# A change to a kernel

A Trainium2 kernel in raw Bass. Each change is traced through the code before it is run; then its result is given, and at the end why.

## The inputs

From the reference program:

~~~python
kernel_name = 'mk_lm_tower_d1_tok_ids1024_r4_56763c'
~~~

The reference program's inputs, by name, type and shape:

~~~text
x: int32 [8, 1024]
L0_tok_emb0: float32 [12500, 256]
L0_tok_emb1: float32 [12500, 64]
L0_tok_emb2: float32 [20000, 16]
L0_tok_emb3: float32 [5000, 4]
L0_tok_proj0: float32 [256, 256]
L0_tok_proj1: float32 [256, 64]
L0_tok_proj2: float32 [256, 16]
L0_tok_proj3: float32 [256, 4]
L0_attn_Wk: float32 [256, 256]
L0_attn_bk: float32 [256]
L0_attn_Wv: float32 [256, 256]
L0_attn_bv: float32 [256]
L0_attn_Wq: float32 [256, 256]
L0_attn_bq: float32 [256]
L0_attn_Wkp: float32 [256, 256]
L0_attn_bkp: float32 [256]
L0_attn_Wqp: float32 [256, 256]
L0_attn_bqp: float32 [256]
L0_attn_phase_scale: float32 [256]
L0_attn_ln_g: float32 [256]
L0_attn_ln_b: float32 [256]
L0_attn_Wo: float32 [256, 256]
L0_attn_bo: float32 [256]
L0_ffn_centroids: float32 [8, 256]
L0_ffn_ln_g: float32 [256]
L0_ffn_ln_b: float32 [256]
L0_ffn_w1: float32 [8, 256, 1024]
L0_ffn_b1: float32 [8, 1024]
L0_ffn_w2: float32 [8, 1024, 256]
L0_ffn_b2: float32 [8, 256]
~~~

## The kernel

This version passes the check below. Parts that the changes do not touch are left out, as marked.

~~~python
from collections import namedtuple
from contextlib import ExitStack
import math
import concourse.bass as bass
from concourse import mybir
F32 = mybir.dt.float32
BF16 = mybir.dt.bfloat16
I32 = mybir.dt.int32
F32R = mybir.dt.float32r
U32 = mybir.dt.uint32
ALU = mybir.AluOpType
ACT = mybir.ActivationFunctionType
AX = mybir.AxisListType
P = 128
D = 256
KC = D // P
SUBS = 4
MT = SUBS * P
CHUNK = 64
EPS = 1e-5
ROW = D + 4
NE = 8
CE = NE + D
STEPS = 11
BIG = -3.0e38
def tower(nc, t):
    T = t["tok"].shape[0] * t["tok"].shape[1]
    NT = T // P
    NM = T // MT
    V, W = t["table"].shape
    E, _, F = t["w1"].shape
    C = T // E
    FC = F // P
    CT_ = C // P
    WCH = [(a, min(P, W - a)) for a in range(0, W, P)]
    assert C % MT == 0 and C // MT == 2 and W <= 3 * P and E == NE
    h1_rows = nc.dram_tensor("h1_rows", (T, ROW), F32, kind="Internal").ap()
    ctx = ExitStack()
    with ctx:
        def sb(name, shape, dt=F32):
            return ctx.enter_context(nc.sbuf_tensor(name, shape, dt))
        def sem(name):
            return ctx.enter_context(nc.semaphore(name))
        banks = [ctx.enter_context(nc.psum_tensor(f"bank{i}", [P, 512], F32)) for i in range(8)]
# ... lines 45 to 67 left out
        BK, BV, BQ, BKP, BQP, PS, LG, LB, FG, FB, BO = range(11)
# ... lines 69 to 125 left out
        def sba(name, shape, dt=F32):
            return phase.enter_context(nc.sbuf_tensor(name, shape, dt))
# ... lines 128 to 168 left out
        onehot = sb("onehot", [P, P, NT], BF16)
        names = """tok_loaded proj_loaded wts_loaded consts vec_loaded prep_act prep_dve prep_pe row_ready
            eT_psum eT_ready h0_psum h0_stats h0_meanvar h0_steps h0_scales h0_plus xhat_ready r1_ready
            xT_psum xhi_ready xlo_ready kqv_psum tanh_done turn_whole turn_frac turn_abs sin_ready cos_ready
# ... lines 173 to 178 left out
        S = namedtuple("Sems", names)(*[sem(n) for n in names])
# ... lines 180 to 185 left out
        SCALED = len(WCH)
        GAINED = SCALED + KC
        CENTRED = GAINED + KC + 1
        SCORED = CENTRED + len(WCH) + KC + 1 + KC
        MIXED = SCORED + KC + 2
        FOLDED = MIXED + 1 + 2 * KC + 4 * KC + 2 * KC
        constants = [0]
        def run(stage, m, *which):
            if 0 <= m < NM:
                stage(m, *which)
        def experts(eng, step):
            for e in range(E):
                step(e, e // 2, e % 2, e < E - 1, e < E - 2)
        def wait_after(eng, s, v):
            if not isinstance(v, int) or v > 0:
                eng.wait_ge(s, v)
        @block.sync
        def _(sp):
# ... lines 204 to 212 left out
            def load_expert(e, b):
                sp.dma_start(w1s[:, b, :, :], t["w1"][e].rearrange("(k p) f -> p k f", p=P)).then_inc(w_loaded[b], 16)
                sp.dma_start(w2s[:, b, :, :], t["w2"][e].rearrange("(k p) f -> p k f", p=P)).then_inc(w_loaded[b], 16)
                sp.dma_start(b1s[:, b, :], t["b1"][e]).then_inc(w_loaded[b], 16)
                sp.dma_start(b2s[:, b, :], t["b2"][e].partition_broadcast(P)).then_inc(w_loaded[b], 16)
# ... lines 218 to 220 left out
            def store(m):
                dst = h1_rows[m * MT:(m + 1) * MT, :].rearrange("(s p) c -> p s c", p=P)
                sp.wait_ge(S.row_scales, m + 1)
                sp.dma_start(dst, hrow[:, m % 2, :, NE:NE + ROW]).then_inc(h_stored[m % 2], 16)
            for m in range(NM):
                store(m)
            for e in range(2, E):
# ... lines 228 to 233 left out
        def _(pl):
            def const(ins):
                constants[0] += 1
                ins.then_inc(S.consts, 1)
                return constants[0]
# ... lines 239 to 263 left out
            const(pl.memset(resets[:, 0:2 * MT:CHUNK], 0.0))
            def gather_rows(m, s):
                wait_after(pl, S.eT_psum, SUBS * (m - 2) + s + 1)
                pl.indirect_dma_start(erow[:, m % 2, s, 0:W], None, t["table"],
                                      bass.IndirectOffsetOnAxis(ap=row_of[:, m * SUBS + s:m * SUBS + s + 1], axis=0)
                                      ).then_inc(e_rows[m % 2][s], 16)
            def pw(out, in_):
                k = in_.shape[1]
                return pl.tensor_tensor(out, in_, neg_half[:, 0:k], ALU.pow)
            def embed_scales(m, pair):
                a = slice(2 * pair, 2 * pair + 2)
                g = slice(m * SUBS + 2 * pair, m * SUBS + 2 * pair + 2)
                pl.wait_ge(S.h0_meanvar, SUBS * m + 2 * pair + 2)
                base = [0]
                def link(ins):
                    _link(pl, S.h0_steps, 6 * m + 3 * pair, base, ins)
                link(pl.tensor_tensor(sc_e[:, 0, a], mv_e[:, a, 1], eps[:, 0:2], ALU.add))
                pl.tensor_tensor(sc_e[:, 2, a], mv_e[:, a, 0], minus1[:, 0:2], ALU.mult).then_inc(S.h0_steps, 1)
                base[0] += 1
                link(pw(sc_e[:, 1, a], sc_e[:, 0, a]))
                pl.tensor_tensor(shift[:, g], sc_e[:, 2, a], sc_e[:, 1, a], ALU.mult).then_inc(S.h0_scales, 1)
            def embed_plus(m, pair):
                a = slice(2 * pair, 2 * pair + 2)
                pl.tensor_tensor(sc_e[:, 3, a], sc_e[:, 1, a], plus1[:, 0:2], ALU.add).then_inc(S.h0_plus, 1)
            def retrieved_scale(m):
                pl.wait_ge(S.r_meanvar, SUBS * (m + 1))
                base = [0]
                _link(pl, S.r_steps, m, base,
                      pl.tensor_tensor(sc_r[:, m % 2, 0, :], mv_r[:, m % 2, :, 1], eps_r[:, :], ALU.add))
                pw(sc_r[:, m % 2, 1, :], sc_r[:, m % 2, 0, :]).then_inc(S.r_scale, 1)
            def row_scalars(m):
                pl.wait_ge(S.h1_meanvar, SUBS * (m + 1))
                base = [0]
                b = m % 2
                mean, var = mv_h[:, b, :, 0], mv_h[:, b, :, 1]
                both = hrow[:, b, :, CE:CE + 4:2]
                s_, nms, rs, last = (hrow[:, b, :, CE + n] for n in range(4))
                nm, nmrs = (nm_h[:, n, :] for n in range(2))
                def link(ins):
                    _link(pl, S.row_steps, 5 * m, base, ins)
                def count(ins):
                    ins.then_inc(S.row_steps, 1)
                    base[0] += 1
                count(pl.tensor_scalar(sc_h[:, :, 0], var, 1.0 + EPS, EPS * EPS, ALU.mult, ALU.add))
                count(pl.tensor_scalar(sc_h[:, :, 1], var, 1.0, EPS, ALU.mult, ALU.add))
                link(pl.tensor_tensor(nm, mean, minus1[:, :], ALU.mult))
                link(pl.tensor_tensor(both, sc_h[:, :, :], neg_half[:, :].unsqueeze(2).broadcast_to([P, SUBS, 2]),
                                      ALU.pow))
                link(pl.tensor_tensor(nmrs, nm, rs, ALU.mult))
                pl.tensor_tensor(nms, nm, s_, ALU.mult)
                pl.tensor_tensor(rs, rs, plus1[:, :], ALU.add)
                pl.tensor_tensor(last, nmrs, shift[:, m * SUBS:(m + 1) * SUBS], ALU.add).then_inc(S.row_scales, 1)
            def save_scores(m):
                b = m % 2
                pl.wait_ge(S.row_scales, m + 1)
                pl.tensor_tensor(scaled[:, :, :], hrow[:, b, :, 0:NE],
                                 hrow[:, b, :, CE:CE + 1].broadcast_to([P, SUBS, E]), ALU.mult
                                 ).then_inc(S.score_step, 1)
                pl.wait_ge(S.score_step, m + 1)
                pl.tensor_tensor(scores[:, :, m * SUBS:(m + 1) * SUBS].rearrange("p e s -> p s e"), scaled[:, :, :],
                                 cent_b[:, :].unsqueeze(1).broadcast_to([P, SUBS, E]), ALU.add
                                 ).then_inc(S.scores_saved, 1)
            pl.wait_ge(S.row_ready, 4)
            for u in range(-3, NM + 3):
                run(embed_plus, u + 1, 0)
                run(gather_rows, u + 2, 3)
                run(gather_rows, u + 3, 0)
                run(gather_rows, u + 3, 1)
                run(embed_scales, u + 1, 1)
                run(embed_plus, u + 1, 1)
                run(save_scores, u - 3)
                run(retrieved_scale, u - 1)
                run(gather_rows, u + 3, 2)
                run(row_scalars, u - 2)
                run(embed_scales, u + 2, 0)
            def gather(b, lst):
                for s in range(SUBS):
                    which = bass.IndirectOffsetOnAxis(ap=lists[:, lst, b * SUBS + s:b * SUBS + s + 1], axis=0)
                    pl.indirect_dma_start(grow[:, b, s, :], None, h1_rows, which).then_inc(g_rows[b], 16)
            def scatter(k, b, lst):
                pl.wait_ge(S.final_done, SUBS * (k + 1))
                pl.sem_inc(S.pool_go, 1)
                for s in range(SUBS):
                    to = bass.IndirectOffsetOnAxis(ap=lists[:, lst, b * SUBS + s:b * SUBS + s + 1], axis=0)
                    pl.indirect_dma_start(t["out"], to, orow[:, b, s, :], None).then_inc(o_stored[b], 16)
            def low_w1(e, b, c):
                pl.wait_ge(S.w1hi_ready, 2 * e + c + 1)
                pl.tensor_tensor(w1lo[:, b, c, :], w1s[:, b, c, :], w1hi[:, b, c, :], ALU.subtract
                                 ).then_inc(S.w1lo_ready, 1)
            low_w1(0, 0, 0)
            low_w1(0, 0, 1)
            for b in range(2):
                pl.wait_ge(h_stored[b], 16 * (NM // 2))
            pl.wait_ge(S.list_ready, 1)
            gather(0, 0)
            def expert(e, half, b, more, more2):
                gather(1, b)
                if more:
                    low_w1(e + 1, 1 - b, 0)
                scatter(2 * e, 0, b)
                if more:
                    pl.wait_ge(S.list_ready, e + 2)
                    pl.sem_inc(S.pool_go, 1)
                    gather(0, 1 - b)
                    low_w1(e + 1, 1 - b, 1)
                scatter(2 * e + 1, 1, b)
            experts(pl, expert)
        @block.scalar
        def _(ac):
            ac.dma_start(vecs[:, :, :], t["vecs"]).then_inc(S.vec_loaded, 16)
            ac.dma_start(centT[:, :, :], t["centT"].rearrange("(k p) n -> p k n", p=P)).then_inc(S.vec_loaded, 16)
            ac.preload_act_table_set("silu_and_others")
            ac.wait_ge(S.consts, constants[0])
            ac.wait_ge(S.vec_loaded, 32)
            for dst, n in ((fb_bc, FB), (lnb_bc, LB), (bo_cols, BO)):
                for k in range(KC):
                    ac.activation(dst[:, k, :], ones[:, :], ACT.Copy, scale=vecs[:, n, k:k + 1]
                                  ).then_inc(S.prep_act, 1)
            def ev_eT(m, s):
                ac.wait_ge(S.eT_psum, SUBS * m + s + 1)
                wait_after(ac, S.h0_psum, SUBS * m + s - 1)
                nfull = 2 * P
                ac.activation(eT[:, s % 2, 0:nfull], banks[0][:, 0:nfull], ACT.Copy)
                ac.activation(eT[0:WCH[2][1], s % 2, nfull:nfull + P], banks[0][0:WCH[2][1], nfull:nfull + P],
                              ACT.Copy).then_inc(S.eT_ready, 1)
            def make_xhat(m, s):
                ac.wait_ge(S.h0_scales, 2 * m + s // 2 + 1)
                if s == 0:
                    wait_after(ac, S.xT_psum, 2 * (m - 1))
                ac.activation(xhat[:, m % 2, s, :], banks[2 + 4 * (s % 2)][:, NE:CE], ACT.Identity,
                              scale=sc_e[:, 1, s:s + 1], bias=shift[:, m * SUBS + s:m * SUBS + s + 1]
                              ).then_inc(S.xhat_ready, 1)
            def round_xT(m, k):
                ac.wait_ge(S.xT_psum, 2 * m + k + 1)
                if k == 0:
                    wait_after(ac, S.kqv_psum, 6 * m)
                ac.activation(xhi[:, k, :], banks[3 + k][:, :], ACT.Copy).then_inc(S.xhi_ready, 1)
            def tanhs(m, n):
                kq, c = n // 2, n % 2
                ac.wait_ge(S.kqv_psum, 6 * m + n + 1)
                wait_after(ac, S.turn_frac, 4 * (m - 1) + n + 1)
                ac.activation(tanh_[:, kq, c * MT:(c + 1) * MT], banks[(5, 3, 4, 5)[n]][:, :], ACT.Tanh,
                              bias=fbias[:, kq, c:c + 1]).then_inc(S.tanh_done, 1)
            def whole_turns(m, n):
                kq, c = n // 2, n % 2
                a = slice(c * MT, (c + 1) * MT)
                ac.wait_ge(S.tanh_done, 4 * m + n + 1)
                wait_after(ac, S.turn_frac, 4 * m + n - 1)
                ac.activation(turns[:, a], tanh_[:, kq, a], ACT.Copy, scale=turns_of[:, c:c + 1]
                              ).then_inc(S.turn_whole, 1)
            def sine(m, kq):
                if kq == 0:
                    wait_after(ac, S.bound_ready, 4 * m)
                else:
                    wait_after(ac, S.mi_sin, m)
                ac.wait_ge(S.turn_frac, 4 * m + 2 * kq + 2)
                ac.activation(sin_[:, kq, :], frac[:, kq, :], ACT.Sin, scale=2 * math.pi).then_inc(S.sin_ready, 1)
            def absolute(m, kq):
                ac.wait_ge(S.turn_frac, 4 * m + 2 * kq + 2)
                wait_after(ac, S.cos_ready, 2 * m + kq)
                ac.activation(fabs[:, :], frac[:, kq, :], ACT.Abs).then_inc(S.turn_abs, 1)
            def cosine(m, kq):
                if kq == 0:
                    wait_after(ac, S.bound_ready, 4 * m)
                else:
                    wait_after(ac, S.mr_cos, m)
                ac.wait_ge(S.turn_abs, 2 * m + kq + 1)
                ac.activation(cos_[:, kq, :], fabs[:, :], ACT.Sin, scale=-2 * math.pi,
                              bias=half_pi[:, 0:1]).then_inc(S.cos_ready, 1)
            for u in range(-1, NM + 4):
                run(round_xT, u - 1, 0)
                run(round_xT, u - 1, 1)
                run(cosine, u - 2, 1)
                run(ev_eT, u, 2)
                run(tanhs, u - 1, 0)
                run(ev_eT, u, 3)
                run(whole_turns, u - 1, 0)
                run(make_xhat, u, 0)
                run(tanhs, u - 1, 1)
                run(make_xhat, u, 1)
                run(tanhs, u - 1, 2)
                run(whole_turns, u - 1, 1)
                run(whole_turns, u - 1, 2)
                run(tanhs, u - 1, 3)
                run(sine, u - 1, 0)
                run(absolute, u - 1, 0)
                run(whole_turns, u - 1, 3)
                run(cosine, u - 1, 0)
                run(ev_eT, u + 1, 0)
                run(ev_eT, u + 1, 1)
                run(make_xhat, u, 2)
                run(sine, u - 1, 1)
                run(make_xhat, u, 3)
                run(absolute, u - 1, 1)
            ac.wait_ge(S.scores_saved, NM)
            ac.activation(place_of[:, :, :], iota_i[:, :].unsqueeze(2).broadcast_to([P, P, NT]), ACT.Copy
                          ).then_inc(S.place_of_ready, 1)
            def round_w1(half, b, c):
                if c == 0:
                    ac.wait_ge(w_loaded[b], 64 * (half + 1))
                ac.activation(w1hi[:, b, c, :], w1s[:, b, c, :], ACT.Copy).then_inc(S.w1hi_ready, 1)
            def normalise(k, kb, half):
                ac.wait_ge(g_rows[kb], 16 * SUBS * (half + 1))
                wait_after(ac, S.nbT_psum, 2 * k)
                for s in range(SUBS):
                    ac.activation(nb[:, s, :], grow[:, kb, s, 0:D], ACT.Identity, scale=grow[:, kb, s, D:D + 1],
                                  bias=grow[:, kb, s, D + 1:D + 2]).then_inc(S.nb_ready, 1)
            def evac_nbT(k, first):
                for c in range(KC):
                    ac.wait_ge(S.nbT_psum, 2 * k + c + 1)
                    if c == 0 and not first:
                        ac.wait_ge(S.nlo_ready, 2 * k)
                    ac.activation(nbT[:, c, :], banks[5 + c][:, :], ACT.Identity, scale=vecs[:, FG, c:c + 1],
                                  bias=vecs[:, FB, c:c + 1]).then_inc(S.nbT_ready, 1)
                for c in range(KC):
                    ac.wait_ge(S.nbT_ready, 2 * k + c + 1)
                    if c == 0 and not first:
                        ac.wait_ge(S.mm1_psum, FC * k)
                    ac.activation(nhi[:, c, :], nbT[:, c, :], ACT.Copy).then_inc(S.nhi_ready, 1)
            def gelus(k, b):
                for f in range(FC):
                    ac.wait_ge(S.mm1_psum, FC * k + f + 1)
                    ac.activation(hT[:, f, :], banks[f % 2][:, :], ACT.Gelu_apprx_tanh,
                                  bias=b1s[:, b, f:f + 1]).then_inc(S.gelu_done, 1)
            round_w1(0, 0, 0)
            round_w1(0, 0, 1)
            normalise(0, 0, 0)
            evac_nbT(0, True)
            def expert(e, half, b, more, more2):
                gelus(2 * e, b)
                if more:
                    round_w1(half + b, 1 - b, 0)
                normalise(2 * e + 1, 1, e)
                evac_nbT(2 * e + 1, False)
                gelus(2 * e + 1, b)
                if more:
                    round_w1(half + b, 1 - b, 1)
                    normalise(2 * e + 2, 0, e + 1)
                    evac_nbT(2 * e + 2, False)
            experts(ac, expert)
        @block.vector
        def _(ve):
            pc = [0]
            def prep(ins):
                pc[0] += 1
                ins.then_inc(S.prep_dve, 1)
                ve.wait_ge(S.prep_dve, pc[0])
            ve.wait_ge(S.tok_loaded, 16)
            rows = V - 1
            def rl(ins, n):
                ins.then_inc(S.row_ready, 1)
                ve.wait_ge(S.row_ready, n)
# ... lines 516 to 521 left out
            def scale_projection():
                ve.wait_ge(S.proj_loaded, 16 * (len(WCH) + 2))
                for k, (a, n) in enumerate(WCH):
                    prep(ve.tensor_scalar(proj[0:n, k, NE:CE], proj[0:n, k, NE:CE], math.sqrt(D), None, ALU.mult))
            def centre_centroids():
                ve.wait_ge(S.vec_loaded, 32)
                for k in range(KC):
                    prep(ve.tensor_scalar(gcent[:, k, :], centT[:, k, :], vecs[:, FG, k:k + 1], None, ALU.mult))
                ve.wait_ge(S.prep_pe, 1)
                for k in range(KC):
                    prep(ve.tensor_tensor(centp[:, k, :], gcent[:, k, :], banks[7][:, 0:E], ALU.subtract))
                prep(ve.tensor_copy(cent_b[:, :], banks[7][:, E:2 * E]))
            def score_columns():
                ve.wait_ge(S.prep_pe, 2)
                ve.wait_ge(S.wts_loaded, 16 * 7)
                for k, (a, n) in enumerate(WCH):
                    prep(ve.tensor_scalar(proj[0:n, k, 0:NE], banks[7][0:n, 32 + k * E:32 + (k + 1) * E], math.sqrt(D),
                                          None, ALU.mult))
                for k in range(KC):
                    prep(ve.tensor_copy(woT[:, k, 0:NE], banks[7][:, 64 + k * E:64 + (k + 1) * E]))
                prep(ve.tensor_copy(bo8[:, :], banks[7][:, 96:96 + E]))
                for k in range(KC):
                    prep(ve.tensor_scalar(gwo[:, k, :], woT[:, k, :], vecs[:, LG, k:k + 1], None, ALU.mult))
            def fold_mix():
                ve.wait_ge(S.prep_pe, 3)
                for k in range(KC):
                    prep(ve.tensor_tensor(wout[:, k, :], gwo[:, k, :], banks[4][:, 0:CE], ALU.subtract))
                prep(ve.tensor_tensor(crow[:, NE:CE], bo_bc[:, :], banks[5][:, NE:CE], ALU.add))
                prep(ve.tensor_tensor(crow[:, 0:NE], bo8[:, :], banks[5][:, 0:NE], ALU.add))
            def split_weights(n, source):
                for k in range(KC):
                    prep(ve.tensor_copy(whi[:, n, k, :], source(k)))
                    prep(ve.tensor_tensor(wlo[:, n, k, :], source(k), whi[:, n, k, :], ALU.subtract))
            def fold_keys():
                prep(ve.tensor_scalar(turns_of[:, :], vecs[:, PS, :], 1.0 / (2 * math.pi), None, ALU.mult))
                split_weights(2, lambda k: wv[:, k, :])
                ve.wait_ge(S.prep_pe, 4)
                split_weights(0, lambda k: banks[4][:, k * D:(k + 1) * D])
                ve.wait_ge(S.prep_pe, 5)
                split_weights(1, lambda k: banks[5][:, k * D:(k + 1) * D])
                for n in range(2):
                    for k in range(KC):
                        prep(ve.tensor_tensor(fbias[:, n, k:k + 1], banks[3][:, 2 * n + k:2 * n + k + 1],
                                              vecs[:, BKP + n, k:k + 1], ALU.add))
            def search_constants():
                prep(ve.tensor_copy(iota_b[:, :], iota_i[:, :]))
                prep(ve.tensor_copy(part_f[:, :], part_i[:, :]))
                prep(ve.tensor_copy(tile_f[:, :], iota_i[:, 0:NT]))
                prep(ve.tensor_copy(digits_f[:, :], digits_i[:, :]))
                for v in range(1, STEPS):
                    prep(ve.tensor_scalar(steps[:, v, :], digits_f[:, 0:7], float(1 << (30 - 3 * v)), None, ALU.mult))
                for n, bits in enumerate((1 << 30, 0, 1 << 30)):
                    if n != 1:
                        prep(ve.tensor_scalar(flips[:, n:n + 1], digits_f[:, 0:1], float(bits), None, ALU.mult))
                prep(ve.tensor_scalar(flips[:, 1:2].bitcast(I32), digits_f[:, 0:1], -float(1 << 30), None, ALU.mult))
                prep(ve.tensor_scalar(flips[:, 1:2].bitcast(I32), flips[:, 1:2].bitcast(I32), (1 << 31) - 1, None,
                                      ALU.bitwise_xor))
            def stats(m, pair, stat_sem, mv_sem, src, st, mv):
                for s in (2 * pair, 2 * pair + 1):
                    ve.bn_stats(st[:, s, :], src(s)).then_inc(stat_sem, 1)
                ve.wait_ge(stat_sem, SUBS * m + 2 * pair + 2)
                ve.sem_inc(S.dve_go, 1)
                for s in (2 * pair, 2 * pair + 1):
                    ve.bn_aggr(mv[:, s, :], st[:, s, :]).then_inc(mv_sem, 1)
            def embed_stats(m, pair):
                ve.wait_ge(S.h0_psum, SUBS * m + 2 * pair + 2)
                stats(m, pair, S.h0_stats, S.h0_meanvar, lambda s: banks[2 + 4 * (s % 2)][:, NE:CE], st_e, mv_e)
            def residual(m, s):
                ve.wait_ge(S.h0_plus, 2 * m + s // 2 + 1)
                ve.wait_ge(S.xhat_ready, SUBS * m + s + 1)
                wait_after(ve, S.h1_ready, SUBS * (m - 3) + s + 1)
                ve.scalar_tensor_tensor(r1[:, m % 3, s, :], banks[2 + 4 * (s % 2)][:, 0:CE], sc_e[:, 3, s:s + 1],
                                        crow[:, :], ALU.mult, ALU.add).then_inc(S.r1_ready, 1)
            def low_xT(m, k):
                ve.wait_ge(S.xhi_ready, 2 * m + k + 1)
                if k == 0:
                    wait_after(ve, S.kqv_psum, 6 * m)
                ve.tensor_tensor(xlo[:, k, :], banks[3 + k][:, :], xhi[:, k, :], ALU.subtract).then_inc(S.xlo_ready, 1)
            def fraction(m, n):
                kq, c = n // 2, n % 2
                a = slice(c * MT, (c + 1) * MT)
                wait_after(ve, S.sin_ready, 2 * (m - 1) + kq + 1)
                wait_after(ve, S.turn_abs, 2 * (m - 1) + kq + 1)
                ve.wait_ge(S.turn_whole, 4 * m + n + 1)
                ve.scalar_tensor_tensor(frac[:, kq, a], tanh_[:, kq, a], turns_of[:, c:c + 1], turns[:, a],
                                        ALU.mult, ALU.subtract).then_inc(S.turn_frac, 1)
            def bind(m, c, n):
                a = slice(c * MT, (c + 1) * MT)
                ve.wait_ge((S.cos_ready, S.sin_ready)[n], 2 * m + 1)
                ve.wait_ge(S.kqv_psum, 6 * m + 5 + c)
                ve.scalar_tensor_tensor(bound[:, n, a], banks[3 + c][:, :], vecs[:, BV, c:c + 1], (cos_, sin_)[n][:, 0, a],
                                        ALU.add, ALU.mult).then_inc(S.bound_ready, 1)
            def sum_chunks(m, n):
                ve.wait_ge(S.bound_ready, 4 * m + 3 + n)
                ve.tensor_tensor_scan(mem[:, n, :], resets[:, :], bound[:, n, :], 0.0, ALU.mult, ALU.add
                                      ).then_inc(S.mem_ready, 1)
            def real_part(m):
                ve.wait_ge(S.mem_ready, 2 * m + 1)
                ve.wait_ge(S.cos_ready, 2 * m + 2)
                wait_after(ve, S.retrieved, m)
                ve.tensor_tensor(part[:, 0, :], mem[:, 0, :], cos_[:, 1, :], ALU.mult).then_inc(S.mr_cos, 1)
            def imag_part(m):
                ve.wait_ge(S.mem_ready, 2 * m + 2)
                ve.wait_ge(S.sin_ready, 2 * m + 2)
                ve.tensor_tensor(part[:, 1, :], mem[:, 1, :], sin_[:, 1, :], ALU.mult).then_inc(S.mi_sin, 1)
            def retrieve(m):
                ve.wait_ge(S.mr_cos, m + 1)
                ve.wait_ge(S.mi_sin, m + 1)
                if m >= 2:
                    ve.wait_ge(S.wo_psum, SUBS * (m - 1))
                    ve.wait_ge(S.rT_psum, 2 * (m - 1))
                ve.tensor_tensor(ret[:, m % 2, :, :].rearrange("p k m -> p (k m)"), part[:, 0, :], part[:, 1, :], ALU.add
                                 ).then_inc(S.retrieved, 1)
            def retrieved_stats(m, pair):
                ve.wait_ge(S.rT_psum, 2 * m + pair + 1)
                stats(m, pair, S.r_stats, S.r_meanvar, lambda s: banks[1][:, (s % 2) * D:(s % 2 + 1) * D], st_r,
                      mv_r[:, m % 2])
            def mix_residual(m, s):
                ve.wait_ge(S.r_scale, m + 1)
                ve.wait_ge(S.r1_ready, SUBS * m + s + 1)
                if m >= 2:
                    ve.wait_ge(h_stored[m % 2], 16 * (m // 2))
                    ve.wait_ge(S.scores_saved, m - 1)
                ve.wait_ge(S.wo_psum, SUBS * m + s + 1)
                ve.scalar_tensor_tensor(hrow[:, m % 2, s, 0:CE], banks[7][:, 0:CE], sc_r[:, m % 2, 1, s:s + 1],
                                        r1[:, m % 3, s, :], ALU.mult, ALU.add).then_inc(S.h1_ready, 1)
            def mixed_stats(m, pair):
                ve.wait_ge(S.h1_ready, SUBS * m + 2 * pair + 2)
                stats(m, pair, S.h1_stats, S.h1_meanvar, lambda s: hrow[:, m % 2, s, NE:CE], st_h, mv_h[:, m % 2])
            scale_projection()
            centre_centroids()
            score_columns()
            fold_mix()
            for u in range(0, NM + 5):
                run(residual, u - 1, 2)
                run(bind, u - 2, 1, 0)
                run(mixed_stats, u - 4, 1)
                run(residual, u - 1, 3)
                run(bind, u - 2, 1, 1)
                run(sum_chunks, u - 2, 0)
                run(low_xT, u - 1, 0)
                run(low_xT, u - 1, 1)
                run(mix_residual, u - 3, 0)
                run(embed_stats, u, 0)
                run(sum_chunks, u - 2, 1)
                run(real_part, u - 2)
                run(imag_part, u - 2)
                run(residual, u, 0)
                run(mix_residual, u - 3, 1)
                run(retrieve, u - 2)
                run(fraction, u - 1, 0)
                run(residual, u, 1)
                run(fraction, u - 1, 1)
                run(mix_residual, u - 3, 2)
                run(retrieved_stats, u - 2, 0)
                run(fraction, u - 1, 2)
                run(mixed_stats, u - 3, 0)
                run(embed_stats, u, 1)
                if u == 0:
                    fold_keys()
                run(retrieved_stats, u - 2, 1)
                if u == NM + 1:
                    search_constants()
                run(fraction, u - 1, 3)
                run(mix_residual, u - 3, 3)
                run(bind, u - 1, 0, 0)
                run(bind, u - 1, 0, 1)
            def begin_search(q):
                ve.wait_ge(S.taken_ready, q) if not isinstance(q, int) or q else ve.wait_ge(S.scores_saved, NM)
                src = scores[:, q, :] if isinstance(q, int) else scores[:, bass.ds(q, 1), :].rearrange("p a n -> p (a n)")
                ve.scalar_tensor_tensor(masked[:, :], taken[:, :], BIG, src, ALU.mult, ALU.add
                                        ).then_inc(S.masked_ready, 1)
                ve.wait_ge(S.masked_ready, q + 1)
            def count_above(q, v):
                n = 3 if v == 0 else 7
                if v:
                    ve.tensor_scalar(cand[:, :], steps[:, v, :], thr[:, 0:1], None, ALU.bitwise_xor
                                     ).then_inc(S.cand_ready, 1)
                    ve.wait_ge(S.cand_ready, (STEPS - 1) * q + v)
                c = first[:, :] if v == 0 else cand[:, :].bitcast(F32)
                ve.tensor_tensor(above[:, 0:n, :], masked[:, :].unsqueeze(1).broadcast_to([P, n, NT]),
                                 c.unsqueeze(2).broadcast_to([P, n, NT]), ALU.is_ge).then_inc(S.above_ready, 1)
                ve.wait_ge(S.above_ready, STEPS * q + v + 1)
                with nc.allow_low_precision(reason="counts up to NT are exact in bfloat16"):
                    ve.tensor_reduce(cnt[:, 0:n], above[:, 0:n, :], AX.X, ALU.add).then_inc(S.cnt_ready, 1)
            def take_digit(q, v):
                ve.wait_ge(S.cnt_psum, STEPS * q + v + 1)
                if v == 0:
                    ve.tensor_scalar(inc[:, :].bitcast(I32), banks[7][:, 0:3], C - 0.5, -1.0, ALU.is_ge, ALU.mult
                                     ).then_inc(S.thr_first, 1)
                    ve.wait_ge(S.thr_first, 3 * q + 1)
                    ve.tensor_tensor(inc[:, :], inc[:, :], flips[:, :], ALU.bitwise_and).then_inc(S.thr_first, 1)
                    ve.wait_ge(S.thr_first, 3 * q + 2)
                    ve.scalar_tensor_tensor(thr[:, :].bitcast(I32), inc[:, 0:1].bitcast(I32), -1,
                                            inc[:, 1:2].bitcast(I32), ALU.bitwise_xor,
                                            ALU.bitwise_xor).then_inc(S.thr_first, 1)
                    ve.wait_ge(S.thr_first, 3 * q + 3)
                    ve.tensor_tensor(thr[:, :], thr[:, :], inc[:, 2:3], ALU.bitwise_xor).then_inc(S.thr_ready, 1)
                else:
                    ve.tensor_scalar(flag[:, :], banks[7][:, 0:7], C - 0.5, None, ALU.is_ge, ALU.add,
                                     accum_out=digit[:, 0:1]).then_inc(S.flag_ready, 1)
                    ve.wait_ge(S.flag_ready, (STEPS - 1) * q + v)
                    ve.tensor_scalar(inc[:, 0:1], digit[:, :], float(1 << (30 - 3 * v)), None, ALU.mult
                                     ).then_inc(S.inc_ready, 1)
                    ve.wait_ge(S.inc_ready, (STEPS - 1) * q + v)
                    ve.tensor_tensor(thr[:, :], thr[:, :], inc[:, 0:1], ALU.bitwise_xor).then_inc(S.thr_ready, 1)
                ve.wait_ge(S.thr_ready, STEPS * q + v + 1)
            def mark(q):
                T_ = thr[:, 0:1].bitcast(F32)
                ve.tensor_scalar(gteq[:, 0, :], masked[:, :], T_, None, ALU.is_gt).then_inc(S.gteq_ready, 1)
                ve.tensor_scalar(gteq[:, 1, :], masked[:, :], T_, None, ALU.is_equal).then_inc(S.gteq_ready, 1)
            def place_tokens(q):
                base = [0]
                def link(ins):
                    _link(ve, S.place_steps, 14 * q, base, ins)
# ... lines 737 to 761 left out
            def write_list(q, b):
                ve.wait_ge(S.list_psum, q + 1)
                ve.tensor_copy(listf[:, :], banks[7][:, 64:64 + 2 * CT_]).then_inc(S.listf_ready, 1)
                ve.wait_ge(S.listf_ready, q + 1)
                if not isinstance(q, int) or q >= 2:
                    for x in range(2):
                        ve.wait_ge(o_stored[x], 16 * SUBS * (q - 1))
                ve.scalar_tensor_tensor(lists[:, b, :], listf[:, CT_:], float(P), listf[:, 0:CT_], ALU.mult, ALU.add
                                        ).then_inc(S.list_ready, 1)
            def prepare_sum(k, kb, b):
                ve.wait_ge(S.nb_ready, SUBS * (k + 1))
                for s in range(SUBS):
                    ve.scalar_tensor_tensor(resb[:, kb, s, 0:D], grow[:, kb, s, 0:D], grow[:, kb, s, D + 2:D + 3],
                                            b2s[:, b, :], ALU.mult, ALU.add).then_inc(S.resb_ready, 1)
            def low_nbT(k):
                for c in range(KC):
                    ve.wait_ge(S.nhi_ready, 2 * k + c + 1)
                    ve.tensor_tensor(nlo[:, c, :], nbT[:, c, :], nhi[:, c, :], ALU.subtract
                                     ).then_inc(S.nlo_ready, 1)
            def finish(k, kb, half, s):
                ve.wait_ge(S.mm2_psum, SUBS * k + s + 1)
                if s == 0:
                    ve.wait_ge(S.resb_ready, SUBS * (k + 1))
                    if not isinstance(half, int) or half >= 1:
                        ve.wait_ge(o_stored[kb], 16 * SUBS * half)
                ve.scalar_tensor_tensor(orow[:, kb, s, :], banks[2 + s % 3][:, 0:D], grow[:, kb, s, D + 3:D + 4],
                                        resb[:, kb, s, 0:D], ALU.add, ALU.add).then_inc(S.final_done, 1)
            def next_round(q, v):
                take_digit(q, v)
                if v < STEPS - 1:
                    count_above(q, v + 1)
                else:
                    mark(q)
            def begin(q):
                begin_search(q)
                count_above(q, 0)
# ... lines 798 to 838 left out
            def wload(eng, half, b):
                eng.wait_ge(w_loaded[1 - b], 64 * (half + 1 + b))
            experts(ve, expert)
        @block.tensor
        def _(pe):
            mm = pe.matmul
            def fold_scores():
                pe.wait_ge(S.prep_dve, GAINED)
                pe.wait_ge(S.prep_act, 2 * 3)
                for c in range(KC):
                    mm(banks[7][:, 0:E], mean_w[:, :], gcent[:, c, :], start=(c == 0), stop=(c == KC - 1))
                for c in range(KC):
                    x = mm(banks[7][:, E:2 * E], fb_bc[:, c, :], centT[:, c, :], start=(c == 0), stop=(c == KC - 1))
                x.then_inc(S.prep_pe, 1)
                pe.wait_ge(S.prep_dve, CENTRED)
                for k, (a, n) in enumerate(WCH):
                    for c in range(KC):
                        mm(banks[7][0:n, 32 + k * E:32 + (k + 1) * E], projn[:, c, a:a + n], centp[:, c, :],
                           start=(c == 0), stop=(c == KC - 1))
                for k in range(KC):
                    for c in range(KC):
                        mm(banks[7][:, 64 + k * E:64 + (k + 1) * E], wo[:, c, k * P:(k + 1) * P], centp[:, c, :],
                           start=(c == 0), stop=(c == KC - 1))
                for c in range(KC):
                    x = mm(banks[7][:, 96:96 + E], bo_cols[:, c, :], centp[:, c, :], start=(c == 0), stop=(c == KC - 1))
                x.then_inc(S.prep_pe, 1)
                pe.wait_ge(S.prep_dve, SCORED)
                for c in range(KC):
                    mm(banks[4][:, 0:CE], mean_w[:, :], gwo[:, c, :], start=(c == 0), stop=(c == KC - 1))
                for c in range(KC):
                    x = mm(banks[5][:, 0:CE], lnb_bc[:, c, :], woT[:, c, :], start=(c == 0), stop=(c == KC - 1))
                x.then_inc(S.prep_pe, 1)
            def fold_keys():
                pe.wait_ge(S.prep_dve, MIXED)
                for n, (wa, wpT, bias) in enumerate(((wk, wkpT, BK), (wq, wqpT, BQ))):
                    for k in range(KC):
                        for c in range(KC):
                            x = mm(banks[4 + n][:, k * D:(k + 1) * D], wa[:, c, k * P:(k + 1) * P], wpT[:, c, :],
                                   start=(c == 0), stop=(c == KC - 1))
                    for k in range(KC):
                        for c in range(KC):
                            x = mm(banks[3][:, 2 * n + k:2 * n + k + 1], wpT[:, c, k * P:(k + 1) * P],
                                   vecs[:, bias, c:c + 1], start=(c == 0), stop=(c == KC - 1))
                    x.then_inc(S.prep_pe, 1)
            def embed_T(m, s):
                pe.wait_ge(e_rows[m % 2][s], 16 * (m // 2 + 1))
                wait_after(pe, S.eT_ready, SUBS * m + s)
                for k, (a, n) in enumerate(WCH):
                    x = pe.transpose(banks[0][0:n, k * P:(k + 1) * P], erow[:, m % 2, s, a:a + n], ident[:, :])
                x.then_inc(S.eT_psum, 1)
            def embed_project(m, s):
                pe.wait_ge(S.eT_ready, SUBS * m + s + 1)
                wait_after(pe, S.xhat_ready, SUBS * m + s - 1)
                wait_after(pe, S.r1_ready, SUBS * m + s - 1)
                for k, (a, n) in enumerate(WCH):
                    x = mm(banks[2 + 4 * (s % 2)][:, 0:CE], eT[0:n, s % 2, k * P:(k + 1) * P], proj[0:n, k, :],
                           start=(k == 0), stop=(k == len(WCH) - 1))
                x.then_inc(S.h0_psum, 1)
            def turn(dst_bank, src, k):
                for s in range(SUBS):
                    x = pe.transpose(banks[dst_bank][:, s * P:(s + 1) * P], src[:, s, k * P:(k + 1) * P], ident[:, :])
                return x
            def memory_T(m, k):
                pe.wait_ge(S.xhat_ready, SUBS * (m + 1))
                wait_after(pe, S.bound_ready, 4 * (m - 1) + 2 * k + 2)
                turn(3 + k, xhat[:, m % 2], k).then_inc(S.xT_psum, 1)
            def project_high(m, n):
                w, c = n // 2, n % 2
                bank = banks[(5, 3, 4, 5, 3, 4)[n]]
                if n == 0:
                    pe.wait_ge(S.xhi_ready, 2 * m + 2)
                    wait_after(pe, S.tanh_done, 4 * m)
                if n >= 3:
                    pe.wait_ge(S.tanh_done, 4 * m + n - 2)
                for wts in (whi, wlo):
                    for k in range(KC):
                        mm(bank[:, :], wts[:, w, k, c * P:(c + 1) * P], xhi[:, k, :], start=(wts is whi and k == 0),
                           stop=False)
            def project_low(m, n):
                w, c = n // 2, n % 2
                bank = banks[(5, 3, 4, 5, 3, 4)[n]]
                if n == 0:
                    pe.wait_ge(S.xlo_ready, 2 * m + 2)
                for k in range(KC):
                    x = mm(bank[:, :], whi[:, w, k, c * P:(c + 1) * P], xlo[:, k, :], start=False, stop=(k == KC - 1))
                x.then_inc(S.kqv_psum, 1)
            def project_kqv(m, n):
                project_high(m, n)
                project_low(m, n)
            def retrieved_T(m, pair):
                pe.wait_ge(S.retrieved, m + 1)
                wait_after(pe, S.r_meanvar, SUBS * m + 2 * pair)
                for s in (2 * pair, 2 * pair + 1):
                    for k in range(KC):
                        x = pe.transpose(banks[1][:, (s % 2) * D + k * P:(s % 2) * D + (k + 1) * P],
                                         ret[:, m % 2, k, s * P:(s + 1) * P], ident[:, :])
                x.then_inc(S.rT_psum, 1)
            def mix_out(m, s):
                pe.wait_ge(S.retrieved, m + 1)
                wait_after(pe, S.h1_ready, SUBS * m + s)
                for k in range(KC):
                    x = mm(banks[7][:, 0:CE], ret[:, m % 2, k, s * P:(s + 1) * P], wout[:, k, :],
                           start=(k == 0), stop=(k == KC - 1))
                x.then_inc(S.wo_psum, 1)
            pe.wait_ge(S.consts, constants[0])
            fold_scores()
            for u in range(0, NM + 4):
                run(embed_project, u - 1, 1)
                run(embed_T, u - 1, 2)
                if u == 2:
                    pe.wait_ge(S.prep_dve, FOLDED)
                run(project_kqv, u - 2, 0)
                run(embed_T, u - 1, 3)
                run(project_kqv, u - 2, 1)
                run(project_kqv, u - 2, 2)
                run(mix_out, u - 4, 1)
                run(project_high, u - 2, 3)
                run(embed_T, u, 0)
                run(project_low, u - 2, 3)
                run(mix_out, u - 4, 2)
                run(embed_project, u - 1, 2)
                run(retrieved_T, u - 3, 0)
                run(embed_project, u - 1, 3)
                if u == 1:
                    fold_keys()
                run(project_high, u - 2, 4)
                run(retrieved_T, u - 3, 1)
                run(project_low, u - 2, 4)
                run(mix_out, u - 4, 3)
                run(project_kqv, u - 2, 5)
                run(mix_out, u - 3, 0)
                run(embed_T, u, 1)
                run(embed_project, u, 0)
                run(memory_T, u - 1, 0)
                run(memory_T, u - 1, 1)
            def count_round(q, v):
                n = 3 if v == 0 else 7
                pe.wait_ge(S.cnt_ready, STEPS * q + v + 1)
                mm(banks[7][:, 0:n], ones16[:, :], cnt[:, 0:n], start=True, stop=True).then_inc(S.cnt_psum, 1)
            def rank_round(q):
                pe.wait_ge(S.gteq_ready, 2 * q + 2)
                g = gteq[:, :, :].rearrange("p g n -> p (g n)")
                mm(banks[7][:, 128:128 + 2 * NT], later16[:, :], g, start=True, stop=True)
                mm(banks[7][:, 128 + 2 * NT:128 + 4 * NT], ones16[:, :], g, start=True, stop=True
                   ).then_inc(S.rank_psum, 1)
            def list_round(q):
                pe.wait_ge(S.onehot_ready, q + 1)
                for j in range(NT):
                    x = mm(banks[7][:, 64:64 + 2 * CT_], onehot[:, :, j], tokhot[:, j, :],
                           start=(j == 0), stop=(j == NT - 1))
                x.then_inc(S.list_psum, 1)
            def ffn_T(k, kb):
                pe.wait_ge(S.nb_ready, SUBS * (k + 1))
                wait_after(pe, S.nbT_ready, 2 * k)
                for c in range(KC):
                    turn(5 + c, nb, c).then_inc(S.nbT_psum, 1)
            def up(k, b, f):
                n = FC * k + f
                if f == 0:
                    pe.wait_ge(S.nhi_ready, 2 * k + 2)
                wait_after(pe, S.gelu_done, n - 1)
                for w, rows in ((w1hi, nhi), (w1lo, nhi), (w1hi, nlo)):
                    if f == 0 and rows is nlo:
                        pe.wait_ge(S.nlo_ready, 2 * k + 2)
                    for c in range(KC):
                        x = mm(banks[f % 2][:, :], w[:, b, c, f * P:(f + 1) * P], rows[:, c, :],
                               start=(w is w1hi and rows is nhi and c == 0), stop=(rows is nlo and c == KC - 1))
                x.then_inc(S.mm1_psum, 1)
            def down(k, kb, b, s):
                if s == 0:
                    wait_after(pe, S.final_done, SUBS * k)
                if s == 3:
                    pe.wait_ge(S.final_done, SUBS * k + 1)
                for f in range(FC):
                    if s == 0 and f >= FC - 2:
                        pe.wait_ge(S.gelu_done, FC * k + f + 1)
                    x = mm(banks[2 + s % 3][:, 0:D], hT[:, f, s * P:(s + 1) * P],
                           w2s[:, b, f, :], start=(f == 0), stop=(f == FC - 1))
                x.then_inc(S.mm2_psum, 1)
            for v in range(STEPS):
# ... lines 1019 to 1053 left out
def _link(eng, sm, before, count, ins):
    count[0] += 1
    ins.then_inc(sm, 1)
    eng.wait_ge(sm, before + count[0])
def kernel(**inputs):
# ... lines 1059 to 1062 left out
    def flat(a):
        return np.ascontiguousarray(a)
    x = g["x"]
    T = x.size
# ... lines 1067 to 1073 left out
    def vec(a):
        return flat(a.reshape(-1, P).T)
# ... lines 1076 to 1094 left out
    t = {n: nc.dram_tensor(f"in_{n}", v.shape, mybir.dt.from_np(v.dtype), kind="ExternalInput").ap()
         for n, v in a.items()}
    t["out"] = nc.dram_tensor("out_rows", (T, D), F32, kind="ExternalOutput").ap()
# ... lines 1098 to 1101 left out
~~~

## The check

Each version is built for the chip and then run in the instruction-level simulator with its race detector on. The run must end, and the outputs must be finite and agree with the reference within bounds. A version can fail by a data race, a semaphore race, a deadlock, NaN or inf, wrong values, a read of memory that it has not written, or a refusal by the build. The simulator fills memory that was never written with NaN and refuses most reads of bytes that still belong to an earlier tile.

## Change 1, to the kernel above

~~~diff
--- before.py
+++ after.py
@@ -324,18 +324,18 @@
                                  cent_b[:, :].unsqueeze(1).broadcast_to([P, SUBS, E]), ALU.add
                                  ).then_inc(S.scores_saved, 1)
             pl.wait_ge(S.row_ready, 4)
-            for u in range(-3, NM + 3):
-                run(embed_plus, u + 1, 0)
-                run(gather_rows, u + 2, 3)
-                run(gather_rows, u + 3, 0)
-                run(gather_rows, u + 3, 1)
-                run(embed_scales, u + 1, 1)
-                run(embed_plus, u + 1, 1)
+            for u in range(-2, NM + 4):
+                run(gather_rows, u + 1, 3)
+                run(embed_scales, u - 1, 1)
+                run(embed_plus, u - 1, 1)
+                run(retrieved_scale, u - 2)
+                run(gather_rows, u + 2, 0)
+                run(row_scalars, u - 3)
                 run(save_scores, u - 3)
-                run(retrieved_scale, u - 1)
-                run(gather_rows, u + 3, 2)
-                run(row_scalars, u - 2)
-                run(embed_scales, u + 2, 0)
+                run(embed_scales, u, 0)
+                run(embed_plus, u, 0)
+                run(gather_rows, u + 2, 1)
+                run(gather_rows, u + 2, 2)
             def gather(b, lst):
                 for s in range(SUBS):
                     which = bass.IndirectOffsetOnAxis(ap=lists[:, lst, b * SUBS + s:b * SUBS + s + 1], axis=0)
@@ -430,31 +430,31 @@
                 ac.wait_ge(S.turn_abs, 2 * m + kq + 1)
                 ac.activation(cos_[:, kq, :], fabs[:, :], ACT.Sin, scale=-2 * math.pi,
                               bias=half_pi[:, 0:1]).then_inc(S.cos_ready, 1)
-            for u in range(-1, NM + 4):
+            for u in range(NM + 3):
+                run(ev_eT, u, 0)
+                run(tanhs, u - 2, 3)
+                run(whole_turns, u - 2, 3)
+                run(make_xhat, u - 1, 2)
+                run(make_xhat, u - 1, 3)
+                run(ev_eT, u, 1)
+                run(sine, u - 2, 1)
                 run(round_xT, u - 1, 0)
                 run(round_xT, u - 1, 1)
+                run(ev_eT, u, 2)
+                run(absolute, u - 2, 1)
                 run(cosine, u - 2, 1)
-                run(ev_eT, u, 2)
                 run(tanhs, u - 1, 0)
                 run(ev_eT, u, 3)
                 run(whole_turns, u - 1, 0)
                 run(make_xhat, u, 0)
                 run(tanhs, u - 1, 1)
                 run(make_xhat, u, 1)
+                run(whole_turns, u - 1, 1)
                 run(tanhs, u - 1, 2)
-                run(whole_turns, u - 1, 1)
                 run(whole_turns, u - 1, 2)
-                run(tanhs, u - 1, 3)
                 run(sine, u - 1, 0)
                 run(absolute, u - 1, 0)
-                run(whole_turns, u - 1, 3)
                 run(cosine, u - 1, 0)
-                run(ev_eT, u + 1, 0)
-                run(ev_eT, u + 1, 1)
-                run(make_xhat, u, 2)
-                run(sine, u - 1, 1)
-                run(make_xhat, u, 3)
-                run(absolute, u - 1, 1)
             ac.wait_ge(S.scores_saved, NM)
             ac.activation(place_of[:, :, :], iota_i[:, :].unsqueeze(2).broadcast_to([P, P, NT]), ACT.Copy
                           ).then_inc(S.place_of_ready, 1)
@@ -652,40 +652,40 @@
             centre_centroids()
             score_columns()
             fold_mix()
-            for u in range(0, NM + 5):
+            for u in range(NM + 4):
+                run(residual, u - 1, 1)
+                run(fraction, u - 2, 1)
+                run(mix_residual, u - 4, 2)
+                run(fraction, u - 2, 2)
+                run(retrieved_stats, u - 3, 0)
+                run(embed_stats, u - 1, 1)
+                if u == 1:
+                    fold_keys()
+                run(mixed_stats, u - 4, 0)
+                run(retrieved_stats, u - 3, 1)
+                if u == NM + 2:
+                    search_constants()
+                run(mix_residual, u - 4, 3)
+                run(bind, u - 2, 0, 0)
+                run(bind, u - 2, 0, 1)
+                run(bind, u - 2, 1, 0)
+                run(bind, u - 2, 1, 1)
+                run(fraction, u - 2, 3)
                 run(residual, u - 1, 2)
-                run(bind, u - 2, 1, 0)
+                run(residual, u - 1, 3)
+                run(sum_chunks, u - 2, 0)
                 run(mixed_stats, u - 4, 1)
-                run(residual, u - 1, 3)
-                run(bind, u - 2, 1, 1)
-                run(sum_chunks, u - 2, 0)
                 run(low_xT, u - 1, 0)
                 run(low_xT, u - 1, 1)
-                run(mix_residual, u - 3, 0)
                 run(embed_stats, u, 0)
                 run(sum_chunks, u - 2, 1)
+                run(mix_residual, u - 3, 0)
                 run(real_part, u - 2)
                 run(imag_part, u - 2)
+                run(mix_residual, u - 3, 1)
+                run(fraction, u - 1, 0)
                 run(residual, u, 0)
-                run(mix_residual, u - 3, 1)
                 run(retrieve, u - 2)
-                run(fraction, u - 1, 0)
-                run(residual, u, 1)
-                run(fraction, u - 1, 1)
-                run(mix_residual, u - 3, 2)
-                run(retrieved_stats, u - 2, 0)
-                run(fraction, u - 1, 2)
-                run(mixed_stats, u - 3, 0)
-                run(embed_stats, u, 1)
-                if u == 0:
-                    fold_keys()
-                run(retrieved_stats, u - 2, 1)
-                if u == NM + 1:
-                    search_constants()
-                run(fraction, u - 1, 3)
-                run(mix_residual, u - 3, 3)
-                run(bind, u - 1, 0, 0)
-                run(bind, u - 1, 0, 1)
             def begin_search(q):
                 ve.wait_ge(S.taken_ready, q) if not isinstance(q, int) or q else ve.wait_ge(S.scores_saved, NM)
                 src = scores[:, q, :] if isinstance(q, int) else scores[:, bass.ds(q, 1), :].rearrange("p a n -> p (a n)")
@@ -942,35 +942,34 @@
                 x.then_inc(S.wo_psum, 1)
             pe.wait_ge(S.consts, constants[0])
             fold_scores()
-            for u in range(0, NM + 4):
-                run(embed_project, u - 1, 1)
-                run(embed_T, u - 1, 2)
-                if u == 2:
-                    pe.wait_ge(S.prep_dve, FOLDED)
-                run(project_kqv, u - 2, 0)
-                run(embed_T, u - 1, 3)
-                run(project_kqv, u - 2, 1)
-                run(project_kqv, u - 2, 2)
-                run(mix_out, u - 4, 1)
-                run(project_high, u - 2, 3)
-                run(embed_T, u, 0)
-                run(project_low, u - 2, 3)
-                run(mix_out, u - 4, 2)
-                run(embed_project, u - 1, 2)
+            for u in range(NM + 4):
                 run(retrieved_T, u - 3, 0)
                 run(embed_project, u - 1, 3)
                 if u == 1:
                     fold_keys()
+                run(mix_out, u - 4, 3)
                 run(project_high, u - 2, 4)
                 run(retrieved_T, u - 3, 1)
                 run(project_low, u - 2, 4)
-                run(mix_out, u - 4, 3)
+                run(embed_T, u, 0)
                 run(project_kqv, u - 2, 5)
+                run(embed_T, u, 1)
                 run(mix_out, u - 3, 0)
-                run(embed_T, u, 1)
+                if u == 1:
+                    pe.wait_ge(S.prep_dve, FOLDED)
+                run(memory_T, u - 1, 0)
                 run(embed_project, u, 0)
-                run(memory_T, u - 1, 0)
                 run(memory_T, u - 1, 1)
+                run(embed_project, u, 1)
+                run(embed_T, u, 2)
+                run(project_kqv, u - 1, 0)
+                run(embed_T, u, 3)
+                run(project_kqv, u - 1, 1)
+                run(project_kqv, u - 1, 2)
+                run(mix_out, u - 3, 1)
+                run(project_kqv, u - 1, 3)
+                run(mix_out, u - 3, 2)
+                run(embed_project, u, 2)
             def count_round(q, v):
                 n = 3 if v == 0 else 7
                 pe.wait_ge(S.cnt_ready, STEPS * q + v + 1)
~~~

### Trace

1. Hunks in order.
   - Pool loop: `range(-2, NM + 4)`, all stages reordered and shifted. It touches `erow`, `sc_e`, `shift`, `sc_r`, `hrow`, `scores`, and h0_steps, h0_scales, h0_plus, r_scale, row_scales and scores_saved.
   - Scalar loop: `range(NM + 3)`. It touches `eT`, `xhat`, `xhi`, `tanh_`, `turns`, `sin_`, `cos_`, `fabs`, and banks 0, 2 to 6.
   - Vector loop: `range(NM + 4)`, with `fold_keys` at u == 1 and `search_constants` at u == NM + 2. It touches banks 1 to 7, `r1`, `bound`, `mem`, `part`, `ret` and `hrow`.
   - Tensor loop: same range, with the FOLDED wait now at u == 1. It touches banks 0 to 7.

2. Trip counts. `C // MT == 2` and E = 8 give NM = 8·C/512 = 16.
   - Pool: `gather_rows(u+2, 0)` starts at m = 0 for u = -2, and `gather_rows(u+1, 3)` starts at u = -1. `row_scalars(u-3)` reaches m = 15 at u = 18, and the last trip is u = 19.
   - Scalar: `cosine(u-2, 1)` reaches 15 at u = 17, and the last trip is 18.
   - Vector and Tensor: `mix_residual(u-4, 3)` and `mix_out(u-4, 3)` reach 15 at u = 19, the last trip.
   - No tile is dropped.

3. Pool counts. Do the running totals still match the order of increments? `embed_scales` runs (0,0) at u = 0, (0,1) and (1,0) at u = 1, then (1,1) and (2,0) at u = 2. The base `6 * m + 3 * pair` follows that order. `h0_plus` becomes 1 after (0,0), 2 after (0,1), 3 after (1,0), 4 after (1,1) and 5 after (2,0). The totals agree.

4. WAR on `sc_e`, which has no m slot. `embed_scales(m, 0)` waits `h0_meanvar` ≥ 4m+2. That needs `embed_stats(m, 0)`, hence `h0_psum` ≥ 4m+2. `embed_project(m, 1)` waits for `xhat_ready` ≥ 4m and `r1_ready` ≥ 4m, so tile m-1's readers have finished. This also orders the moved `embed_plus`, and its read of `sc_e[:, 1, a]` follows the waiting `link(pw(...))`.

5. Bank reuse in the moved Tensor stages.
   - `memory_T(m, k)` waits `bound_ready` ≥ 4(m-1)+2k+2. The bind order (0,0), (0,1), (1,0), (1,1) is kept, so the c = k readers of bank 3+k are finished.
   - `project_high(m, 0)` on bank 5 waits `tanh_done` ≥ 4m, and n = 3, 4, 5 wait for tanhs 0, 1, 2.
   - `sum_chunks(m, 0)` waits for 4m+3, which is the third bind, (1,0). These are ordered.

6. Start of the pipeline. Can `fold_keys` at u == 1 stall? Vector first runs `residual(0, 1)` and `embed_stats(0, 1)`, which need h0_psum 4. Tensor gives that with `embed_project(0, 3)` at u = 1, just before its own `fold_keys`. Vector's `fold_keys` then meets prep_pe 4 and 5. Tensor waits FOLDED before `memory_T(0, 0)`, the first new write to banks 3 to 5. No cycle here.

7. Tensor against Vector in a middle trip u. `embed_project(u, 0)` needs `r1_ready` 4u-1, from `residual(u-1, 2)`. On Vector that follows `bind(u-2, 1, 1)`, which needs `kqv_psum` 6(u-2)+6. `project_kqv(u-2, 5)` stands earlier in Tensor's trip u. `bind(u-2, 0, 0)` needs `cosine(u-2, 0)`, the end of Scalar's trip u-1. That in turn needs `turn_frac` 4(u-2)+2, from `fraction(u-2, 1)` at the head of Vector's trip u, behind only `residual(u-1, 1)`, whose xhat precedes the sine on Scalar. This link makes progress provided that Pool supplies `h0_plus`.

8. Does Pool supply it? Pool's new trip has `run(retrieved_scale, u - 2)`, then `run(row_scalars, u - 3)`, `run(save_scores, u - 3)`, `run(embed_scales, u, 0)` and `run(embed_plus, u, 0)`. At u = 0 and u = 1 `retrieved_scale` gets m = -2 and -1 and is skipped. At u = 2 it runs with m = 0 and executes `pl.wait_ge(S.r_meanvar, SUBS * (m + 1))`, that is r_meanvar ≥ 4. At that point Pool has issued `embed_plus(1, 1)`, so `h0_plus` can reach 4 and no more.

9. Who raises r_meanvar to 4? Only `retrieved_stats`, which increments twice per pair. Vector has `run(retrieved_stats, u - 3, 0)` and `run(retrieved_stats, u - 3, 1)`, so tile 0 is handled in Vector's trip u = 3. Vector's trip u = 2 must finish first. Near its end it has `run(residual, u, 0)`, which is `residual(2, 0)`, with `ve.wait_ge(S.h0_plus, 2 * m + s // 2 + 1)`, that is h0_plus ≥ 5. The fifth increment is `embed_plus(2, 0)`, queued on Pool behind the wait of step 8.

10. Can anything break the ring? The waits stand in each engine's own instruction stream, and the Trainium skill's "PSUM — Partial Sum Buffer" calls the VectorE and GpSimdE queues strict FIFO, so neither stage overtakes. `h0_plus` has no other incrementer in the printed code. The names in left-out lines 204 to 212, 218 to 220, 228 to 233 and 239 to 263 are not visible, but one-time increments there would upset the per-tile totals of step 3. The same trip also holds back `make_xhat(2, 0)`, which waits h0_scales ≥ 5 from `embed_scales(2, 0)`, likewise behind the Pool wait.

11. Before the change, did the same pair close? Old Pool trip u = 1 ran `embed_plus(2, 0)` first and `retrieved_scale(0)` later, so h0_plus reached 5 without r_meanvar. The new order puts the producer after the wait, while Vector still places `residual(m+2, 0)` ahead of `retrieved_stats(m, 1)`. The ring is therefore real and new.

12. Weighing. Pool stands at r_meanvar ≥ 4 and Vector at h0_plus ≥ 5, each needing an instruction queued behind the other's wait. It does not depend on timing and is met at tile 2 on every schedule. No race or bad read was found on the way there. The forecast is a deadlock.

Verdict before the run: it deadlocks (chance of passing: 2 in 100).

### Result

The version deadlocked.

~~~text
DeadlockException: Deadlock detected!
simulate(): machine quiescent with 7 timeline(s) still parked — deadlock:
  Core 0: DVE waits for PL, PL waits for DVE.
  Core 0: DVE is stuck at I-3344 (EventSemaphore, just before kernel.py:593): h0_plus (Sem116) is 4 and must be >= 5. PL I-276 (TensorTensor, kernel.py:287) would add 1, but comes 8 instructions after I-262, where PL is stuck; 27 more instructions would add to it.
  Core 0: PL is stuck at I-262 (TensorTensor, kernel.py:292): r_meanvar (Sem136) is 0 and must be >= 4. DVE I-3365 (BNStatsAggregate, kernel.py:585) would add 1, but comes 13 instructions after I-3344, where DVE is stuck; 63 more instructions would add to it.
  Core 0: ACT is stuck at I-1584 (EventSemaphore, just before kernel.py:393): h0_scales (Sem115) is 4 and must be >= 5. PL I-275 (TensorTensor, kernel.py:284) would add 1, but comes 7 instructions after I-262, where PL is stuck; 27 more instructions would add to it.
  Core 0: SP is stuck at I-75 (DMACopy, kernel.py:224): row_scales (Sem144) is 0 and must be >= 1. PL I-316 (TensorTensor, kernel.py:315) would add 1, but comes 31 instructions after I-262, where PL is stuck; 15 more instructions would add to it.
  Core 0: PE is stuck at I-7306 (EventSemaphore, just before kernel.py:894): xhat_ready (Sem117) is 8 and must be >= 9. ACT I-1585 (Activation, kernel.py:393) would add 1, but comes 1 instruction after I-1584, where ACT is stuck; 55 more instructions would add to it.
~~~

## Trying a fix

Steps 8 to 10 found it: PL at r_meanvar 0 of 4, DVE at h0_plus 4 of 5. Pool needs `retrieved_scale(u - 3)`. The same slip hides in `row_scalars(u - 3)`: `mixed_stats(u - 3, 1)` follows `residual(u, 2)`, needing the later `embed_plus(u, 1)`. It needs u - 4, and `save_scores` with it.

~~~diff
--- before.py
+++ after.py
@@ -329,8 +329,8 @@
                 run(embed_scales, u - 1, 1)
                 run(embed_plus, u - 1, 1)
-                run(retrieved_scale, u - 2)
+                run(retrieved_scale, u - 3)
                 run(gather_rows, u + 2, 0)
-                run(row_scalars, u - 3)
-                run(save_scores, u - 3)
+                run(row_scalars, u - 4)
+                run(save_scores, u - 4)
                 run(embed_scales, u, 0)
                 run(embed_plus, u, 0)
~~~

In trip u each Pool wait now needs only Vector work that sits behind `embed_plus(u - 1, 1)` at most, and `r_scale` still precedes `mix_residual(u - 3, 0)`. Tile 15 is reached at u = 18 and u = 19, inside the range. The two-slot `hrow` is guarded by `h_stored` and `scores_saved` for tile m - 2, issued one trip earlier. The remaining risk is a race between the reordered stages or a conflict in left-out lines; it looks small. Chance of passing: 88 in 100.

The patched version passed the check.

The pass confirms that both shifts together end the hang and bring no race in the simulator; the patched version was not run on a chip. It cures the fault. "Pool needs `retrieved_scale(u - 3)`" is too strong: the old stage placed after `run(embed_plus, u, 0)` would also open the first ring. The `row_scalars` ring was never run alone. Against change 1, the retrieved scales, row scalars and scores stand one trip later in Pool's program order.

## Why change 1 failed

The rule comes from the code: an engine's waits stand in program order, so a producer that another engine waits for must be issued before any wait that only work queued behind that other engine's wait can meet. The old order kept it: `embed_plus(2, 0)` headed trip u = 1, before `retrieved_scale(0)`.

No run showed the second ring; the code gives it by the same rule. The old Pool loop issued `embed_plus(3, 1)` in trip 2 ahead of `row_scalars(0)`, while the change put it in trip 4 and `row_scalars(0)` in trip 3. The same cycle would hang a chip, though that was not run.

The trace in hindsight. The forecast was right. Steps 8 and 9 decided it: they name the same two waits, counts and queued producers as the message. Step 10's `make_xhat(2, 0)` at `h0_scales` ≥ 5 is also where ACT is parked.

The counts hold on recount. NM = 16 agrees with the message: 1 + 27 further `h0_plus` increments on top of 4 make 32, and 1 + 63 for `r_meanvar` make 64. Step 10 admitted that left-out lines could hold increments, and these totals leave room for none.

One detail of step 6 is false and changes nothing. Of its two stages only `embed_stats(0, 1)` needs `h0_psum` 4. `residual(0, 1)` waits for `h0_plus` 1 and `xhat_ready` 2, and `embed_project(0, 3)`, which gives the fourth `h0_psum`, itself waits for its `r1_ready` 2.

Step 6's doubt is settled for the simulator. PE stands at `xhat_ready` 8 against 9, the wait of `embed_project(2, 2)`, well past `fold_keys` and the FOLDED wait.

The trace stopped at the first ring and did not test `row_scalars(u - 3)` against `embed_plus(u, 1)`. The patched version moves that stage too, together with `save_scores`, which waits for the `row_scales` increment that `row_scalars` gives on the same engine.

To carry over. When stages in several engines' software-pipelined loops are reordered or shifted, write out for the starting trips and for one full trip what each engine has issued before every cross-engine wait, and check that no ring of two or more engines forms in which each engine waits for a producer queued behind the next one's wait. Go on after the first such ring, since a deadlock hides the next.
